# A change to a kernel

A Trainium2 kernel in Tile for eight cores. Each change is traced through the code before it is run; then its result is given, and at the end why.

## The inputs

From the reference program:

~~~python
kernel_name = 'mk_adaln_d1_jaxref_r4_a8c630'
_drawn_inputs = setup_float32
def setup_float32(seed: int=0):
    np.random.seed(seed)
    _w = jnp.asarray
    def _L0_attn_setup():
        import jax, jax.numpy as jnp
        import numpy as np
        B, S, DIM = (2, 512, 256)
        H, DH = (16, 64)
        WIN = 128
        key = jax.random.key(0)
        k1, k2, k3 = jax.random.split(key, 3)
        x = jax.random.normal(k1, (B, S, DIM), dtype=jnp.float32)
        Wqkv = jax.random.normal(k2, (DIM, 3 * H * DH), dtype=jnp.float32) * DIM ** (-0.5)
        Wout = jax.random.normal(k3, (H * DH, DIM), dtype=jnp.float32) * (H * DH) ** (-0.5)
        return {'x': x, 'Wqkv': Wqkv, 'Wout': Wout}
    _L0_attn_in = _L0_attn_setup()
    def _L0_ffn_setup():
        import math
        import jax, jax.numpy as jnp
        import numpy as np
        B, L, D, FF, E, K = (4, 512, 256, 1024, 8, 2)
        CAPACITY_FACTOR = 1.25
        T = B * L
        CAP = math.ceil(CAPACITY_FACTOR * T * K / E)
        key = jax.random.key(0)
        ks = jax.random.split(key, 7)
        return {'h': jax.random.normal(ks[0], (B, L, D), dtype=jnp.float32), 'gate_w': 0.02 * jax.random.normal(ks[1], (E, D), dtype=jnp.float32), 'gate_b': jnp.zeros((E,), dtype=jnp.float32), 'W1': 0.02 * jax.random.normal(ks[2], (E, D, FF), dtype=jnp.float32), 'b1': jnp.zeros((E, FF), dtype=jnp.float32), 'W2': 0.02 * jax.random.normal(ks[3], (E, FF, D), dtype=jnp.float32), 'b2': jnp.zeros((E, D), dtype=jnp.float32)}
    _L0_ffn_in = _L0_ffn_setup()
    _L0_c = _w((lambda *s: np.random.randn(*s).astype(np.float32) * 0.05)(2, 256))
    _L0_wmod = _w((lambda *s: np.random.randn(*s).astype(np.float32) * 0.05)(256, 6 * 256) * 256 ** (-0.5))
    _d = {'L0_attn_x': _L0_attn_in['x'], 'L0_attn_Wqkv': _L0_attn_in['Wqkv'], 'L0_attn_Wout': _L0_attn_in['Wout'], 'L0_ffn_gate_w': _L0_ffn_in['gate_w'], 'L0_ffn_gate_b': _L0_ffn_in['gate_b'], 'L0_ffn_W1': _L0_ffn_in['W1'], 'L0_ffn_b1': _L0_ffn_in['b1'], 'L0_ffn_W2': _L0_ffn_in['W2'], 'L0_ffn_b2': _L0_ffn_in['b2'], 'L0_c': _L0_c, 'L0_wmod': _L0_wmod}
    _x0 = _d['L0_attn_x']
    _d['L0_attn_x'] = jax.random.normal(jax.random.fold_in(jax.random.key(0), 1), (2, 2048, 256), dtype=_x0.dtype)
    del _x0
    return _d
def setup_float32(seed=0):
    import zlib
    import numpy as np
    out = dict(_drawn_inputs(seed))
    spreads = {'L0_ffn_gate_b': (0.0, 0.8), 'L0_ffn_b1': (0.0, 0.8), 'L0_ffn_b2': (0.0, 0.8)}
    factors = {'L0_ffn_gate_w': 5.811, 'L0_ffn_W1': 7.522, 'L0_ffn_W2': 6.024}
    for name, (base, spread) in spreads.items():
        noise = np.random.default_rng([zlib.crc32(name.encode()), seed]).standard_normal(out[name].shape)
        drawn = base * np.exp(spread * noise) if base else spread * noise
        out[name] = jnp.asarray(drawn.astype(out[name].dtype))
    for name, factor in factors.items():
        out[name] = (out[name] * factor).astype(out[name].dtype)
    return out
def setup_inputs():
    return {k: jnp.asarray(v).astype(jnp.bfloat16) for k, v in setup_float32(0).items()}
~~~

## The kernel

This version passes the check below. Parts that the changes do not touch are left out, as marked.

~~~python
import concourse.bass as bass
import concourse.tile as tile
from concourse import mybir
BF = mybir.dt.bfloat16
HF = mybir.dt.float16
F32 = mybir.dt.float32
U32 = mybir.dt.uint32
I32 = mybir.dt.int32
ACTF = mybir.ActivationFunctionType
ALU = mybir.AluOpType
AX = mybir.AxisListType
ENG = mybir.EngineType
# ... lines 13 to 18 left out
def kernel(tc, ins, outs):
# ... lines 20 to 28 left out
    with tc.sbuf_pool(name="const", bufs=1) as cp, tc.sbuf_pool(name="work", bufs=2) as wp, \
            tc.psum_pool(name="ps", bufs=1) as pp:
        bufs = {"s": 3, "a": 4, "acc": 1}
        def psum(tag, shape, dt, name):
            return pp.tile(shape, dt, name=name, tag=tag, bufs=bufs[tag])
# ... lines 34 to 36 left out
        x_mine = lambda i: x[0, bass.ds(q_s * 512 + i * 256, 256), :].rearrange("(n p) d -> p n d", p=128)
        nc.sync.dma_start(out=x_sb[:, 1:3, :], in_=x_mine(0))
        nc.sync.dma_start(out=x_sb[:, 0, :], in_=x[0, bass.ds(hs, 128), :])
# ... lines 40 to 58 left out
        b2n = cp.tile([128, 256], BF, name="b2n")
        nc.gpsimd.memset(b2n[:], 0.0)
        nc.sync.dma_start(out=b2n[0:8, :], in_=b2[:, :])
        w1_sb = cp.tile([128, 8, 2, 1024], BF, name="w1_sb")
        w2_sb = cp.tile([128, 8, 8, 256], BF, name="w2_sb")
        for e in range(8):
            nc.sync.dma_start(out=w1_sb[:, e], in_=W1[e].rearrange("(k p) f -> p k f", p=128))
            nc.sync.dma_start(out=w2_sb[:, e], in_=W2[e].rearrange("(k p) d -> p k d", p=128))
# ... lines 67 to 70 left out
        wps_ = psum("s", [128, 512], F32, "warm")
        def warm(n):
            for i in range(n):
                nc.tensor.matmul(wps_[:], lhsT=wz[:, 0:128], rhs=wz[:], start=True, stop=True)
        warm(6)
# ... lines 76 to 79 left out
        nc.gpsimd.affine_select(out=ident[:], in_=ones_f[:], compare_op=ALU.is_equal, fill=0.0, base=0,
# ... lines 81 to 84 left out
        nc.gpsimd.affine_select(out=tri_b[:], in_=ones_b[:], compare_op=ALU.is_ge, fill=0.0, base=0,
                                pattern=[[1, 128]], channel_multiplier=-1)
        iota8 = cp.tile([128, 8], F32, name="iota8")
        nc.gpsimd.iota(iota8[:], pattern=[[1, 8]], base=0, channel_multiplier=0, allow_small_or_imprecise_dtypes=True)
        iotaS = cp.tile([128, 512], HF, name="iotaS")
        nc.gpsimd.iota(iotaS[:], pattern=[[1, 512]], base=1, channel_multiplier=0, allow_small_or_imprecise_dtypes=True)
        iota1 = cp.tile([128, 256], HF, name="iota1")
        nc.gpsimd.iota(iota1[:], pattern=[[1, 256]], base=1, channel_multiplier=0, allow_small_or_imprecise_dtypes=True)
# ... lines 93 to 98 left out
        nc.vector.tensor_copy(flag[:], ptab[:, bass.ds(pid_v, 1)])
# ... lines 100 to 104 left out
        nc.vector.tensor_copy(ltm[:], lt_i[:].rearrange("p j r -> p (j r)")[:, bass.ds(pid_v * 8, 8)])
        fmask = cp.tile([128, 1], F32, name="fmask")
        nc.vector.tensor_scalar(out=fmask[:], in0=flag[:], scalar1=-1.0, scalar2=1e30, op0=ALU.add, op1=ALU.mult)
# ... lines 108 to 118 left out
        nc.scalar.activation(out=ce[:], in_=cT[:], func=ACTF.Exp, scale=-1.0)
        nc.vector.tensor_scalar(out=ce[:], in0=ce[:], scalar1=1.0, scalar2=None, op0=ALU.add)
        nc.vector.reciprocal(out=ce[:], in_=ce[:])
        sc = cp.tile([128, 2], F32, name="sc")
        nc.vector.tensor_tensor(out=sc[:], in0=cT[:], in1=ce[:], op=ALU.mult)
# ... lines 124 to 126 left out
        def mod_cols(m0, m1):
            modp = psum(side[0], [128, 512], F32, "modp")
            for m in range(m0, m1):
# ... lines 130 to 133 left out
            nc.vector.tensor_copy(modT[:].rearrange("p a b -> p (a b)")[:, m0:m1], modp[:, m0:m1])
# ... lines 135 to 143 left out
        def gate(g, m):
            shape = list(m.shape)
            sg = wp.tile(shape, F32, name="sg%d" % shape[1], bufs=1)
            nc.vector.tensor_scalar(out=sg[:], in0=m, scalar1=0.0, scalar2=2.0, op0=ALU.is_ge, op1=ALU.mult)
            yield
            mag = wp.tile(shape, F32, name="mag%d" % shape[1], bufs=1)
            nc.vector.scalar_tensor_tensor(out=mag[:], in0=sg[:], scalar=-1.0, in1=m, op0=ALU.add, op1=ALU.mult)
# ... lines 151 to 153 left out
            nc.vector.scalar_tensor_tensor(out=g, in0=sg[:], scalar=-1.0, in1=mag[:], op0=ALU.add, op1=ALU.mult)
# ... lines 155 to 164 left out
        def ln1(blocks, between=lambda: None):
            n = len(blocks)
            lo, hi = min(blocks), max(blocks) + 1
            rs1 = wp.tile([128, n], F32, name="rs1%d" % lo)
            nc.scalar.activation(out=rs1[:], in_=mv1[:, lo:hi, 1], func=ACTF.Ln, bias=eps_t[:, 0:1])
            nc.scalar.activation(out=rs1[:], in_=rs1[:], func=ACTF.Exp, scale=-0.5)
# ... lines 171 to 174 left out
            nmr = wp.tile([128, 1], F32, name="nmr")
            last = blocks[-1]
            nc.vector.scalar_tensor_tensor(out=nmr[:], in0=mv1[:, last, 0:1], scalar=-1.0, in1=rs1[:, last - lo:last - lo + 1],
                                           op0=ALU.mult, op1=ALU.mult)
            for i in blocks[:-1]:
                nc.vector.tensor_scalar(out=h_n[:, i, :], in0=x_sb[:, i, :], scalar1=mv1[:, i, 0:1], scalar2=rs1[:, i - lo:i - lo + 1],
                                        op0=ALU.subtract, op1=ALU.mult)
            yield
            nc.scalar.activation(out=h_n[:, last, :], in_=x_sb[:, last, :], func=ACTF.Identity, scale=rs1[:, last - lo:last - lo + 1],
                                 bias=nmr[:, 0:1])
            i0, i1 = lo, hi
            for k in range(2):
# ... lines 187 to 192 left out
                if k == 0:
                    nc.scalar.activation(out=dst, in_=src, func=ACTF.Identity, scale=ca1[:, k:k + 1], bias=sa[:, k:k + 1])
                else:
                    nc.vector.tensor_scalar(out=dst, in0=src, scalar1=ca1[:, k:k + 1], scalar2=sa[:, k:k + 1],
                                            op0=ALU.mult, op1=ALU.add)
                yield
        def first_mod():
            for _ in mod_cols(0, 4):
                pass
            nc.vector.tensor_scalar(out=ca1[:], in0=modT[:, 1, :], scalar1=1.0, scalar2=None, op0=ALU.add)
            warm(5)
            stats1((3, 4))
        def emit(g, n=1000):
            for _ in range(n):
                if next(g, "end") == "end":
# ... lines 208 to 213 stand in the diff
        nc.gpsimd.memset(v_sb[:, :, :, 64:65], 1.0)
        nc.gpsimd.tensor_scalar(out=v_sb[:, 0, :, 64:65], in0=v_sb[:, 0, :, 64:65], scalar1=flag[:, 0:1], scalar2=None,
                                op0=ALU.mult)
        def v_half(j, hf):
            yield "psum"
            ps = psum(side[0], [128, 512], F32, "vps")
            for k in range(2):
                nc.tensor.matmul(ps[:], lhsT=hT[:, k, j * 128:(j + 1) * 128],
                                 rhs=wqkv_sb[:, k, 2048 + hf * 512:2048 + (hf + 1) * 512], start=(k == 0), stop=(k == 1))
            yield
            dst = v_sb[:, j, hf * 8:hf * 8 + 8, 0:64]
            src = ps[:].rearrange("p (h d) -> p h d", d=64)
            if j == 0 and hf == 0:
                nc.vector.tensor_scalar(out=dst, in0=src, scalar1=flag[:, 0:1], scalar2=None, op0=ALU.mult)
            elif j == 0:
                nc.scalar.activation(out=dst, in_=src, func=ACTF.Identity, scale=flag[:, 0:1])
            elif hf == 0:
                nc.vector.tensor_copy(dst, src)
            else:
                nc.scalar.copy(out=dst, in_=src)
            yield
        def qk_pair(hf, p):
# ... lines 236 to 240 left out
            nc.scalar.copy(out=qT[:, p, q0:q0 + 256], in_=ps[:, 0:256])
# ... lines 242 to 248 left out
        def attn_scores(hf, p):
# ... lines 250 to 256 left out
            pt = wp.tile([128, 2, 2, 2, 128], HF, name="pt", bufs=4)
            for h in range(2):
                nc.scalar.activation(out=pt[:, h].rearrange("p b c d -> p (b c d)"), in_=pss[h][:], func=ACTF.Exp, scale=0.125)
            for b in range(2):
                sgn = 1 if b == 0 else -1
                nc.gpsimd.affine_select(out=pt[:, :, :, b, :], in_=pt[:, :, :, b, :], compare_op=ALU.is_ge, fill=0.0,
                                        base=(-1 if b == 0 else 0), pattern=[[0, 2], [0, 2], [-sgn, 128]],
                                        channel_multiplier=sgn)
            return pt
        def attn_av(hf, p, pt):
# ... lines 267 to 274 left out
            o = wp.tile([128, 2, 128], HF, name="o", bufs=4)
            nc.vector.tensor_tensor(out=o[:].rearrange("q i (h d) -> q i h d", d=64),
                                    in0=ops[:, :, :, 0:64], in1=rec.to_broadcast([128, 2, 2, 64]), op=ALU.mult)
            return o
        def attn_tr(hf, p, o):
# ... lines 280 to 282 left out
            oT = wp.tile([128, 256], HF, name="oT", bufs=4)
# ... lines 284 to 290 left out
        def sums_in_range(hf):
            rec = rec_all[:, hf].rearrange("p a b c -> p (a b c)")
            cl = wp.tile([128, 32], F32, name="cl", bufs=1)
            nc.vector.tensor_scalar(out=cl[:], in0=rec, scalar1=1.0 / 32768.0, scalar2=64.0, op0=ALU.max, op1=ALU.min)
            yield
            eq = wp.tile([128, 32], F32, name="eq", bufs=1)
            nc.vector.tensor_tensor(out=eq[:], in0=cl[:], in1=rec, op=ALU.is_equal)
            yield "psum"
            ps = psum("a", [1, 32], F32, "okp")
            nc.tensor.matmul(ps[:], lhsT=one_c[:], rhs=eq[:], start=True, stop=True)
            yield
# ... lines 302 to 311 stand in the diff
            ptt = wp.tile([128, 512], HF, name="ptt", tag="ohw2", bufs=1)
            o = wp.tile([128, 2, 128], F32, name="so", tag="yb", bufs=1)
            col = wp.tile([128, 4], F32, name="col", bufs=1)
            mx, rc = col[:, 0:2], col[:, 2:4]
            nc.tensor.matmul(acc[:].rearrange("p a b -> p (a b)"), lhsT=wz[:, 0:128], rhs=wz[:], start=True, stop=True)
            qp = wp.tile([128, 256], HF, name="qp", bufs=1)
            kp = wp.tile([128, 384], HF, name="kp", bufs=1)
            vp = wp.tile([128, 3, 130], HF, name="vp", bufs=1)
            wo = wp.tile([128, 256], HF, name="wo", bufs=1)
            with tc.For_i(0, 8) as p:
                nc.vector.tensor_copy(qp[:], qT[:, bass.ds(p, 1), hf * 256:hf * 256 + 256].rearrange("r o d -> r (o d)"))
                nc.vector.tensor_copy(kp[:], kT[:, bass.ds(p, 1), hf * 256:hf * 256 + 384].rearrange("r o d -> r (o d)"))
                nc.vector.tensor_copy(vp[:], v_sb[:].rearrange("p b h d -> p b (h d)")[:, 2 * hf:2 * hf + 3, bass.ds(p * 130, 130)])
                nc.vector.tensor_copy(wo[:], woutg[:, bass.ds(p, 1), :].rearrange("p o d -> p (o d)"))
                for i in range(2):
# ... lines 327 to 334 left out
                    if kb == 0:
                        nc.vector.tensor_scalar(out=s3[:, :, 0:128], in0=s3[:, :, 0:128], scalar1=fmask[:, 0:1], scalar2=None, op0=ALU.add)
                    for base, sgn in ((-1, 1), (128, -1)):
                        nc.gpsimd.affine_select(out=s3, in_=s3, compare_op=ALU.is_ge, fill=-1e30, base=base,
                                                pattern=[[0, 2], [sgn, 256]], channel_multiplier=-sgn)
                    nc.vector.tensor_reduce(out=mx, in_=s3, op=ALU.max, axis=AX.X)
                    nc.vector.tensor_scalar(out=mx, in0=mx, scalar1=-0.125, scalar2=None, op0=ALU.mult)
                    for h in range(2):
                        nc.scalar.activation(out=s3[:, h, :], in_=s3[:, h, :], func=ACTF.Exp, scale=0.125, bias=mx[:, h:h + 1])
# ... lines 344 to 352 left out
                    nc.vector.tensor_tensor(out=o[:, i, :].rearrange("p (h d) -> p h d", h=2), in0=av[:, :, 0:64],
                                            in1=rc.unsqueeze(2).to_broadcast([128, 2, 64]), op=ALU.mult)
# ... lines 355 to 361 left out
        cstB = cp.tile([128, 8], F32, name="cstB")
        sumB = cp.tile([128, 8], F32, name="sumB")
        b1f = cp.tile([128, 8, 8], F32, name="b1f")
        gb_b = cp.tile([128, 256], F32, name="gb_b")
        cbR = cp.tile([128, 256], F32, name="cbR")
        sbR = cp.tile([128, 256], F32, name="sbR")
        woutg = cp.tile([128, 8, 256], HF, name="woutg")
        ga_b = cp.tile([128, 256], F32, name="ga_b")
        def prep_ga():
            yield "psum"
            yield from mod_cols(4, 12)
            nc.vector.tensor_scalar(out=cb1[:], in0=modT[:, 4, :], scalar1=1.0, scalar2=None, op0=ALU.add)
# ... lines 374 to 378 left out
            nc.vector.tensor_scalar(out=cbR[:], in0=gp[:, 256:512], scalar1=1.0, scalar2=None, op0=ALU.add)
            yield
            yield from gate(ga_b[:], gp[:, 0:256])
        def prep_sb():
# ... lines 383 to 386 left out
            nc.vector.tensor_copy(sbR[:], gp[:, 0:256])
            yield
        def prep_gb():
            yield "psum"
            gp = psum(side[0], [128, 512], F32, "gp")
            mod_rows(gp, 0, 5)
            yield
            yield from gate(gb_b[:], gp[:, 0:256])
        def prep_gate():
            gwTf = wp.tile([128, 2, 8], F32, name="gwTf", bufs=1)
            sbB = wp.tile([128, 2, 128], F32, name="sbB", bufs=1)
# ... lines 398 to 408 left out
            for k in range(2):
                nc.vector.tensor_scalar(out=gwm[:, k, :], in0=gwTf[:, k, :], scalar1=cb1[:, k:k + 1], scalar2=None, op0=ALU.mult)
            yield "psum"
            ps2 = psum(side[0], [128, 512], F32, "cstp")
            for k in range(2):
                nc.tensor.matmul(ps2[:, 0:8], lhsT=sbB[:, k, :], rhs=gwTf[:, k, :], start=(k == 0), stop=(k == 1))
            for k in range(2):
                nc.tensor.matmul(ps2[:, 8:16], lhsT=ones_f[:], rhs=gwm[:, k, :], start=(k == 0), stop=(k == 1))
            yield
            nc.vector.tensor_tensor(out=cstB[:], in0=ps2[:, 0:8], in1=gbias[:], op=ALU.add)
            nc.vector.tensor_copy(sumB[:], ps2[:, 8:16])
            yield
# ... lines 421 to 426 stand in the diff
            bl = slice(2 * hf, 2 * hf + 2)
            for i in range(2):
                nc.vector.tensor_tensor(out=x1[:, 2 * hf + i, :], in0=acc[:, i, :], in1=x_sb[:, 1 + 2 * hf + i, :], op=ALU.add)
                yield
            st = wp.tile([128, 2, 6], F32, name="st")
            for i in range(2):
                nc.vector.bn_stats(out=st[:, i, :], in_=x1[:, 2 * hf + i, :])
                yield
            for i in range(2):
                nc.vector.bn_aggr(out=mv2[:, 2 * hf + i, :], in_=st[:, i, :])
            yield "psum"
            tq = psum("a", [128, 512], F32, "tq")
            for i in range(2):
                for k in range(2):
                    nc.tensor.transpose(tq[:, (2 * i + k) * 128:(2 * i + k + 1) * 128], x1[:, 2 * hf + i, k * 128:(k + 1) * 128], ident[:])
            yield
            nc.scalar.activation(out=rs2[:, bl], in_=mv2[:, bl, 1], func=ACTF.Ln, bias=eps_t[:, 0:1])
            x1T = wp.tile([128, 512], F32, name="x1T", bufs=1)
            nc.scalar.copy(out=x1T[:], in_=tq[:])
            yield
            nc.scalar.activation(out=rs2[:, bl], in_=rs2[:, bl], func=ACTF.Exp, scale=-0.5)
            yield "psum"
            lp = psum("a", [128, 512], F32, "lp")
            for i in range(2):
                for k in range(2):
# ... lines 452 to 474 stand in the diff
        slot = cp.tile([128, 4, 2], F32, name="slot")
        prb = cp.tile([128, 4, 2], F32, name="prb")
        cc_ = [cp.tile([128, 3, 24], F32, name="cc%d" % h) for h in range(2)]
        nb = [cp.tile([128, 2, 8], I32, name="nb%d" % h) for h in range(2)]
        incs = {}
        done = set()
        def routing(hf):
            bl = slice(2 * hf, 2 * hf + 2)
            for i in range(2 * hf, 2 * hf + 2):
                nc.vector.max(out=m8[:, i, :], in_=lg[:, i, :])
            yield
            for i in range(2 * hf, 2 * hf + 2):
                nc.vector.max_index(out=ix[:, i, :], in_max=m8[:, i, :], in_values=lg[:, i, :])
            yield
            nc.vector.tensor_tensor(out=oh[:, bl, 0:2, :], in0=ix[:, bl, 0:2].unsqueeze(3).to_broadcast([128, 2, 2, 8]),
                                    in1=iota8[:].unsqueeze(1).unsqueeze(1).to_broadcast([128, 2, 2, 8]), op=ALU.is_equal)
            yield
            nc.vector.tensor_tensor(out=oh[:, bl, 2, :], in0=oh[:, bl, 0, :], in1=oh[:, bl, 1, :], op=ALU.add)
            yield "psum"
            ps = psum("a", [128, 512], F32, "cps")
            f = lambda i: oh[:, 2 * hf + i].rearrange("p c e -> p (c e)")
            nc.tensor.matmul(ps[:, 48:72], lhsT=ones_b[:], rhs=f(0), start=True, stop=False)
            nc.tensor.matmul(ps[:, 48:72], lhsT=ones_b[:], rhs=f(1), start=False, stop=True)
            nc.tensor.matmul(ps[:, 0:24], lhsT=tri_b[:], rhs=f(0), start=True, stop=True)
            nc.tensor.matmul(ps[:, 24:48], lhsT=ones_b[:], rhs=f(0), start=True, stop=False)
            nc.tensor.matmul(ps[:, 24:48], lhsT=tri_b[:], rhs=f(1), start=False, stop=True)
            yield
            yield
            cc = cc_[hf]
            nc.vector.tensor_copy(cc[:].rearrange("p i f -> p (i f)"), ps[:, 0:72])
            yield
            n_e = cc[:, 2, 16:24]
            nc.vector.tensor_scalar(out=nb[hf][:, 0, :], in0=n_e, scalar1=1.0, scalar2=None, op0=ALU.max)
            inc = incs[hf] = wp.tile([128, 8], F32, name="inc")
            nc.vector.tensor_tensor_scan(out=inc[:], data0=n_e, data1=zero8[:], initial=0.0, op0=ALU.add, op1=ALU.add)
            yield
            nc.vector.tensor_tensor(out=nb[hf][:, 1, :], in0=inc[:], in1=n_e, op=ALU.subtract)
            done.add(hf)
            yield
        def places(hf):
            bl = slice(2 * hf, 2 * hf + 2)
            cc, inc = cc_[hf], incs[hf]
            nc.vector.tensor_tensor(out=inc[:], in0=inc[:], in1=cc[:, 2, 16:24], op=ALU.subtract)
            yield
            sl = wp.tile([128, 2, 8], F32, name="sl")
            nc.vector.tensor_tensor(out=sl[:], in0=cc[:, 0:2, 16:24], in1=inc[:].unsqueeze(1).to_broadcast([128, 2, 8]), op=ALU.add)
            yield
            sl2 = wp.tile([128, 2, 2, 8], F32, name="sl2")
            nc.vector.tensor_tensor(out=sl2[:], in0=sl[:].unsqueeze(2).to_broadcast([128, 2, 2, 8]), in1=oh[:, bl, 0:2, :], op=ALU.mult)
            yield
            nc.vector.tensor_reduce(out=slot[:, bl, :], in_=sl2[:], op=ALU.add, axis=AX.X)
            yield
        def probs():
            ex = wp.tile([128, 4, 8], F32, name="ex", bufs=1)
            nc.vector.tensor_tensor(out=ex[:], in0=m8[:], in1=m8[:, :, 0:1].to_broadcast([128, 4, 8]), op=ALU.subtract)
            yield
            nc.scalar.activation(out=ex[:], in_=ex[:], func=ACTF.Exp)
            yield
            yield
            se = wp.tile([128, 4, 1], F32, name="se", bufs=1)
            nc.vector.tensor_reduce(out=se[:], in_=ex[:], op=ALU.add, axis=AX.X)
            yield
            nc.vector.reciprocal(out=se[:], in_=se[:])
            yield
            nc.vector.tensor_tensor(out=prb[:], in0=ex[:, :, 0:2], in1=se[:].to_broadcast([128, 4, 2]), op=ALU.mult)
            yield
        ybT = [cp.tile([128, 2, 768], BF, name="ybT%d" % h) for h in range(2)]
        ytiles = []
        engs = {"pe": (nc.tensor, ENG.PE), "act": (nc.scalar, ENG.Activation), "dve": (nc.vector, ENG.DVE)}
        one_i = cp.tile([1, 2], I32, name="one_i")
        nc.vector.memset(one_i[:], 1)
        nc.vector.memset(one_i[:, 1:2], 256)
        why = "constants, or counts and bases of 256 tokens"
        consts = {key: nc.values_load_multi_w_load_instructions(one_i[0:1, :], engines=[et], min_val=1, max_val=256,
                                                                skip_runtime_bounds_check_because=why)[1]
                  for key, (_, et) in engs.items()}
        def y_psum(tag):
# ... lines 552 to 557 stand in the diff
            if waiting and not psum_ok:
                return
            waiting.clear()
            while chain:
                try:
                    if next(chain[0]):
                        waiting.append(1)
                    return
                except StopIteration:
                    chain.pop(0)
        class Experts:
            def __init__(self, rates):
                self.rates = rates
                self.shp, self.ns, self.base, self.posr = {}, {}, {}, {}
                self.ohe, self.xg, self.hm = {}, {}, {}
            def load(self, hf):
                self.posr[hf] = wp.tile([128, 2, 8], F32, name="posr")
                nc.vector.tensor_tensor(out=self.posr[hf][:], in0=cc_[hf][:, 0:2, 16:24], in1=oh[:, 2 * hf:2 * hf + 2, 2, :], op=ALU.mult)
                ld = lambda r, et, lo, hi: nc.values_load_multi_w_load_instructions(
                    nb[hf][0:1, r, :], engines=[et], min_val=lo, max_val=hi, skip_runtime_bounds_check_because=why)[1]
                self.ns[hf] = {key: ld(0, engs[key][1], 1, 256) for key in ("dve", "pe", "act")}
                self.base[hf] = ld(1, ENG.Activation, 0, 512)
            def pick(self, e):
                for key in ("dve", "pe", "act"):
                    eng = engs[key][0]
                    one, step = consts[key]
                    n = self.ns[e // 8][key][e % 8]
                    r = (e % 4) * 2
                    self.shp[key, e] = eng.shape_register(r)
                    if key == "act":
                        eng.move_shape([self.shp[key, e]], [[(one, n)]])
                    elif key == "pe":
                        self.shp["pe0", e] = eng.shape_register(r + 1)
                        eng.move_shape([self.shp[key, e], self.shp["pe0", e]], [[(one, n)], [(0, n)]])
                    else:
                        self.shp["dve2", e] = eng.shape_register(r + 1)
                        eng.move_shape([self.shp[key, e], self.shp["dve2", e]], [[(one, n)], [(step, 2), (one, n)]])
                sdve = self.shp["dve", e]
                self.ohe[e] = []
                for i in range(2):
                    o = wp.tile([128, 256], BF, name="ohe%d" % i, bufs=3)
                    nc.vector.tensor_scalar(out=o[:].shape_from_register(sdve), in0=iota1[:].shape_from_register(sdve),
                                            scalar1=self.posr[e // 8][:, i, e % 8:e % 8 + 1], scalar2=None, op0=ALU.is_equal)
                    self.ohe[e].append(o)
            def gather(self, e):
                hf, spe = e // 8, self.shp["pe", e]
                ps = psum("a", [128, 2, 256], F32, "xps")
                ohe = self.ohe.pop(e)
                for k in range(2):
                    for i in range(2):
                        nc.tensor.matmul(ps[:, k, :].shape_from_register(spe), lhsT=h2b[:, 2 * hf + i, k * 128:(k + 1) * 128],
                                         rhs=ohe[i][:].shape_from_register(spe), start=(i == 0), stop=(i == 1))
                xg = wp.tile([128, 2, 256], BF, name="xg", bufs=3)
                s2 = self.shp["dve2", e]
                nc.vector.tensor_copy(xg[:].shape_from_register(s2), ps[:].shape_from_register(s2))
                self.xg[e] = xg
            def mm1(self, e, f0):
                spe, sact, sdve2 = self.shp["pe", e], self.shp["act", e], self.shp["dve2", e]
                xg = self.xg[e]
                hm = self.hm.setdefault(e, [])
                for f in (f0, f0 + 2):
                    on_act = f == f0
                    o = psum("s" if on_act else "a", [128, 2, 256], F32, "hps")
                    for j in range(2):
                        for k in range(2):
                            nc.tensor.matmul(o[:, j, :].shape_from_register(spe), lhsT=w1_sb[:, e % 8, k, (f + j) * 128:(f + j + 1) * 128],
                                             rhs=xg[:, k, :].shape_from_register(spe), start=(k == 0), stop=(k == 1 and on_act))
                        if not on_act:
                            c0 = e % 8 * 8 + f + j
                            nc.tensor.matmul(o[:, j, :].shape_from_register(spe), lhsT=b1n[:],
                                             rhs=ident_b[:, c0:c0 + 1].to_broadcast([128, 256]).shape_from_register(self.shp["pe0", e]),
                                             start=False, stop=True)
                    m = wp.tile([128, 2, 256], BF, name="hm%d" % f, bufs=2)
                    if on_act:
                        for j in range(2):
                            nc.scalar.activation(out=m[:, j, :].shape_from_register(sact), in_=o[:, j, :].shape_from_register(sact),
                                                 func=ACTF.Relu, bias=b1f[:, e % 8, f + j:f + j + 1])
                        for _ in range(self.rates[e // 8][0]):
                            fill()
                    else:
                        nc.vector.tensor_scalar(out=m[:].shape_from_register(sdve2), in0=o[:].shape_from_register(sdve2),
                                                scalar1=0.0, scalar2=None, op0=ALU.max)
                        for _ in range(self.rates[e // 8][1]):
                            fill()
                    hm += [m[:, 0, :], m[:, 1, :]]
# ... lines 643 to 655 stand in the diff
                if e + 1 < 16:
                    self.gather(e + 1)
                if e < 16:
                    self.mm1(e, 0)
                for m in mid:
                    m()
                if 0 <= e - 2:
                    self.store(e - 2)
                if 0 <= e - 1:
                    self.mm2(e - 1, 0)
                if e < 16:
                    self.mm1(e, 4)
                if 0 <= e - 1:
                    self.mm2(e - 1, 1)
        every = cp.tile([128, 8, 16], F32, name="every")
        cw = cp.tile([128, 4, 2], F32, name="cw")
        def exchange_counts():
            cnt2 = cp.tile([128, 16], F32, name="cnt2")
            nc.vector.tensor_tensor(out=cnt2[:], in0=cc_[0][:, 2, 0:16], in1=cc_[1][:, 2, 0:16], op=ALU.add)
            with tc.collective(replica_groups=[list(range(8))], shared_outs=[every[:]], sems=1) as cc:
                (recv,) = cc.sems
                inc = cc.remote_dma_broadcast_einops(every[:], cnt2[:], remote_sem=recv, repeat="R p f -> S p R f")
                cc.wait_inc(recv, inc, acquire=[every[:]])
            yield
        def keep_weights():
            base = cp.tile([128, 16], F32, name="base")
            ev2 = cp.tile([128, 16, 8], F32, name="ev2")
            nc.vector.tensor_tensor(out=ev2[:], in0=every[:].rearrange("p r f -> p f r"),
                                    in1=ltm[:].unsqueeze(1).to_broadcast([128, 16, 8]), op=ALU.mult)
            yield
            nc.vector.tensor_reduce(out=base[:], in_=ev2[:], op=ALU.add, axis=AX.X)
            yield
            base1 = cp.tile([128, 16], F32, name="base1")
            nc.vector.tensor_tensor(out=base1[:], in0=base[:], in1=cc_[0][:, 2, 0:16], op=ALU.add)
            pos = cp.tile([128, 4, 16], F32, name="pos")
            for hf, b in ((0, base), (1, base1)):
                nc.vector.tensor_tensor(out=pos[:, 2 * hf:2 * hf + 2, :], in0=cc_[hf][:, 0:2, 0:16],
                                        in1=b[:].unsqueeze(1).to_broadcast([128, 2, 16]), op=ALU.add)
                yield
            nc.vector.scalar_tensor_tensor(out=pos[:], in0=pos[:], scalar=CAP, in1=oh[:, :, 0:2, :].rearrange("p i c e -> p i (c e)"),
                                           op0=ALU.is_le, op1=ALU.mult)
            yield
            nc.vector.tensor_reduce(out=cw[:], in_=pos[:].rearrange("p i (c e) -> p i c e", c=2), op=ALU.add, axis=AX.X)
            yield
            nc.vector.tensor_tensor(out=cw[:], in0=cw[:], in1=prb[:], op=ALU.mult)
# ... lines 701 to 703 left out
        def slots(hf):
            if hf == 0:
                late["ohs"] = cp.tile([128, 2, 2, 2, 512], BF, name="ohs", tag="kT")
            ohs_ = late["ohs"]
            for i in range(2):
                for ch in range(2):
                    nc.gpsimd.tensor_scalar(out=ohs_[:, hf, i, ch, :], in0=iotaS[:], scalar1=slot[:, 2 * hf + i, ch:ch + 1], scalar2=None,
                                            op0=ALU.is_equal)
                    yield
        def diagonals(hf):
            if hf == 0:
                late["diag"] = wp.tile([128, 4, 2, 128], BF, name="diag", tag="ohw", bufs=1)
            diag = late["diag"]
            for i in range(2):
                for ch in range(2):
                    b = 2 * hf + i
                    nc.vector.tensor_scalar(out=diag[:, b, ch, :], in0=ident_b[:], scalar1=cw[:, b, ch:ch + 1], scalar2=None, op0=ALU.mult)
                yield
        def weights(hf):
            ohs_, diag = late["ohs"], late["diag"]
            for j in range(2):
# ... lines 725 to 732 left out
                nc.scalar.copy(out=ohT[hf][:, 2 * j:2 * j + 2, :], in_=wps[:])
                yield
        res = [cp.tile([128, 2, 256], BF, name="res%d" % h) for h in range(2)]
        def combine(hf):
            yb = wp.tile([128, 4, 256], BF, name="yb", bufs=1)
            for j in range(2):
                yt = psum("a", [128, 2, 256], BF, "ytp")
                for s in range(2):
                    for k in range(2):
                        q = 2 * j + s
                        nc.tensor.transpose(yt[:, s, k * 128:(k + 1) * 128], ybT[hf][:, k, q * 128:(q + 1) * 128], ident_b[:])
                yield
                nc.vector.tensor_tensor(out=yb[:, 2 * j:2 * j + 2, :], in0=yt[:], in1=gb_b[:].unsqueeze(1).to_broadcast([128, 2, 256]), op=ALU.mult)
                yield
            yield
            for i in range(2):
# ... lines 749 to 753 left out
                nc.vector.tensor_tensor(out=res[hf][:, i, :], in0=ps[:], in1=x1[:, 2 * hf + i, :], op=ALU.add)
                yield
        of = out[:, :, :].rearrange("b s d -> (b s) d").rearrange("(r i p) d -> p r i d", r=8, p=128)
        def send(hf, work=()):
            fin = cp.tile([128, 2, 8, 256], BF, name="fin%d" % hf, tag="wqkv_sb" if hf == 0 else "kq")
            with tc.collective(replica_groups=[list(range(8))], shared_outs=[fin[:, 0], fin[:, 1]], sems=2) as cc:
                for w in work:
                    emit(w)
                incs = [cc.remote_dma_broadcast_einops(fin[:, i], res[hf][:, i, :], remote_sem=cc.sems[i], repeat="R p f -> S p R f")
                        for i in range(2)]
                for i in range(2):
                    cc.wait_inc(cc.sems[i], incs[i], acquire=[fin[:, i]])
            for i in range(2):
                nc.sync.dma_start(out=of[:, :, 2 * hf + i, :], in_=fin[:, i])
        for j in (1, 2, 0):
            for h in range(2):
                emit(v_half(j, h))
# ... lines 771 to 777 stand in the diff
                    fill(psum_ok or t >= 9 or side[0] == "acc")
            def project(u):
                hf, p = seq[u]
                if p == 0:
                    accs[hf] = psum("acc", [128, 2, 256], F32, "acc")
                attn_proj(p, oTs.pop(u), accs[hf])
# ... lines 784 to 789 stand in the diff
                    chain.extend([post(0, accs[0]), routing(0)])
                rest(True)
            if t - 2 in pts:
                os_[t - 2] = attn_av(*seq[t - 2], pts.pop(t - 2))
                rest()
# ... lines 795 to 800 stand in the diff
                project(t - 4)
            rest(True)
        ex = Experts(((1, 2), (1, 1)))
        qk_pair(0, 0)
        side[0] = "acc"
        chain.extend([prep_ga(), ln1((3, 4)), v_half(3, 0), v_half(3, 1), v_half(4, 0), v_half(4, 1), prep_gate(), prep_sb()])
        for t in range(9):
            if t == 4:
                side[0] = "a"
            at(t, 1 if t < 6 else 2)
            if 2 <= t:
                nc.gpsimd.tensor_tensor(out=woutg[:, t - 2, :], in0=wout_sb[:, t - 2, :], in1=ga_b[:], op=ALU.mult)
# ... lines 813 to 838 stand in the diff
        ex.pick(2)
        ex.gather(1)
        ex.mm1(0, 0)
        at(17, 0)
        chain.append(sums_in_range(1))
# ... lines 844 to 860 stand in the diff
        ex.load(1)
        ex.step(6)
        ex.step(7)
        while chain:
            fill()
        chain.extend([keep_weights(), diagonals(0), weights(0)])
        ex.step(8)
        ex.step(9)
        chain.extend([combine(0), diagonals(1), weights(1)])
        for g in range(10, 17):
            ex.step(g)
            if g == 14:
                send(0)
        while chain:
            fill()
        ex.store(15)
        send(1, [combine(1)])
        order.__exit__(None, None, None)
~~~

## The check

Each version is built for the chip and then run in the instruction-level simulator with its race detector on. The run must end, and the outputs must be finite and agree with the reference within bounds. A version can fail by a data race, a semaphore race, a deadlock, NaN or inf, wrong values, a read of memory that it has not written, or a refusal by the build. The simulator fills memory that was never written with NaN and refuses most reads of bytes that still belong to an earlier tile. Tile gives a tile its slot at its first write; tiles of one tag take their slots in the order in which the code first writes them, while other ready work may be reordered; a deadlock over slots is found when the kernel is built.

## Change 1, to the kernel above

~~~diff
--- before.py
+++ after.py
@@ -208,6 +208,7 @@
                     return
         stats1((1, 2, 0))
         emit(ln1((1, 2, 0), first_mod))
+        warm(4)
         qT = cp.tile([128, 8, 512], HF, name="qT", tag="kq")
         kT = cp.tile([128, 8, 640], HF, name="kT", tag="kT")
         v_sb = cp.tile([128, 5, 16, 65], HF, name="v_sb")
@@ -302,10 +303,8 @@
             ok = wp.tile([1, 1], I32, name="ok")
             nc.vector.tensor_reduce(out=ok[:], in_=ps[:], op=ALU.min, axis=AX.X)
             yield
-            yield
             oks[hf] = nc.values_load_multi_w_load_instructions(ok[0:1, 0:1], min_val=0, max_val=128,
                                                                skip_runtime_bounds_check_because="a count of 128 rows")[1][0]
-            yield
         def attend_safe(hf, acc):
             bank, bank2 = [psum("s", [128, 512], F32, "bank%d" % i) for i in range(2)]
             ss = wp.tile([128, 512], F32, name="ss", tag="ohw", bufs=1)
@@ -421,6 +420,7 @@
         x1 = cp.tile([128, 4, 256], F32, name="x1")
         mv2 = cp.tile([128, 4, 2], F32, name="mv2")
         rs2 = cp.tile([128, 4], F32, name="rs2")
+        mb2 = cp.tile([128, 4], F32, name="mb2")
         h2b = cp.tile([128, 4, 256], BF, name="h2b")
         lg = cp.tile([128, 4, 8], F32, name="lg")
         def post(hf, acc):
@@ -452,23 +452,28 @@
                     nc.tensor.matmul(lp[:, i * 8:i * 8 + 8], lhsT=x1T[:, (2 * i + k) * 128:(2 * i + k + 1) * 128], rhs=gwm[:, k, :],
                                      start=(k == 0), stop=(k == 1))
             yield
-            mb = wp.tile([128, 2], F32, name="mb")
-            nc.vector.scalar_tensor_tensor(out=mb[:], in0=mv2[:, bl, 0], scalar=-1.0, in1=rs2[:, bl], op0=ALU.mult, op1=ALU.mult)
+            nc.vector.scalar_tensor_tensor(out=mb2[:, bl], in0=mv2[:, bl, 0], scalar=-1.0, in1=rs2[:, bl], op0=ALU.mult, op1=ALU.mult)
             cs = wp.tile([128, 2, 8], F32, name="cs")
             for i in range(2):
-                nc.vector.scalar_tensor_tensor(out=cs[:, i, :], in0=sumB[:], scalar=mb[:, i:i + 1], in1=cstB[:], op0=ALU.mult, op1=ALU.add)
+                nc.vector.scalar_tensor_tensor(out=cs[:, i, :], in0=sumB[:], scalar=mb2[:, 2 * hf + i:2 * hf + i + 1], in1=cstB[:], op0=ALU.mult, op1=ALU.add)
             yield
             for i in range(2):
                 nc.vector.scalar_tensor_tensor(out=lg[:, 2 * hf + i, :], in0=lp[:, i * 8:i * 8 + 8], scalar=rs2[:, 2 * hf + i:2 * hf + i + 1],
                                                in1=cs[:, i, :], op0=ALU.mult, op1=ALU.add)
             yield
-        def modulate(hf):
-            for i in range(2 * hf, 2 * hf + 2):
-                hm_ = wp.tile([128, 256], F32, name="hmod", bufs=1)
+        def modulate(i, on_dve):
+            hm_ = wp.tile([128, 256], F32, name="hmod", bufs=2)
+            if on_dve:
                 nc.vector.scalar_tensor_tensor(out=hm_[:], in0=x1[:, i, :], scalar=mv2[:, i, 0:1], in1=cbR[:], op0=ALU.subtract, op1=ALU.mult)
                 yield
                 nc.vector.scalar_tensor_tensor(out=h2b[:, i, :], in0=hm_[:], scalar=rs2[:, i:i + 1], in1=sbR[:], op0=ALU.mult, op1=ALU.add)
-                yield
+            else:
+                nc.scalar.activation(out=hm_[:], in_=x1[:, i, :], func=ACTF.Identity, scale=rs2[:, i:i + 1], bias=mb2[:, i:i + 1])
+                yield
+                nc.gpsimd.tensor_tensor(out=hm_[:], in0=hm_[:], in1=cbR[:], op=ALU.mult)
+                yield
+                nc.gpsimd.tensor_tensor(out=h2b[:, i, :], in0=hm_[:], in1=sbR[:], op=ALU.add)
+            yield
         m8 = cp.tile([128, 4, 8], F32, name="m8")
         ix = cp.tile([128, 4, 8], U32, name="ix")
         oh = cp.tile([128, 4, 3, 8], BF, name="oh")
@@ -552,6 +557,8 @@
             y = psum(tag, [128, 2, 256], F32, "y_" + tag)
             nc.tensor.matmul(y[:].rearrange("p a b -> p (a b)"), lhsT=wz[:, 0:128], rhs=wz[:], start=True, stop=True)
             ytiles.append(y)
+        def ytile(e):
+            return ytiles[0 if e % 2 == 0 or e == 1 else 1]
         chain = []
         waiting = []
         def fill(psum_ok=True):
@@ -643,13 +650,13 @@
             def mm2(self, e, k):
                 spe, hm = self.shp["pe", e], self.hm[e]
                 for f in range(8):
-                    nc.tensor.matmul(ytiles[e % 2][:, k, :].shape_from_register(spe), lhsT=w2_sb[:, e % 8, f, k * 128:(k + 1) * 128],
+                    nc.tensor.matmul(ytile(e)[:, k, :].shape_from_register(spe), lhsT=w2_sb[:, e % 8, f, k * 128:(k + 1) * 128],
                                      rhs=hm[f].shape_from_register(spe), start=(f == 0), stop=False)
-                nc.tensor.matmul(ytiles[e % 2][:, k, :].shape_from_register(spe), lhsT=b2n[:, k * 128:(k + 1) * 128],
+                nc.tensor.matmul(ytile(e)[:, k, :].shape_from_register(spe), lhsT=b2n[:, k * 128:(k + 1) * 128],
                                  rhs=ident_b[:, e % 8:e % 8 + 1].to_broadcast([128, 256]).shape_from_register(self.shp["pe0", e]),
                                  start=False, stop=True)
             def store(self, e):
-                nc.scalar.copy(out=ybT[e // 8][:, :, bass.ds(self.base[e // 8][e % 8], 256)], in_=ytiles[e % 2][:])
+                nc.scalar.copy(out=ybT[e // 8][:, :, bass.ds(self.base[e // 8][e % 8], 256)], in_=ytile(e)[:])
             def step(self, e, mid=()):
                 if e + 2 < 16:
                     self.pick(e + 2)
@@ -771,7 +778,7 @@
         seq = [(hf, p) for hf in range(2) for p in range(8)]
         pts, os_, oTs, accs = {}, {}, {}, {}
         N = len(seq)
-        def at(t, n):
+        def at(t, n, mid=lambda: None):
             ns = [n] * 4 if isinstance(n, int) else list(n)
             def rest(psum_ok=False):
                 for _ in range(ns.pop(0)):
@@ -784,6 +791,8 @@
             if t + 1 < N:
                 qk_pair(*seq[t + 1])
                 if t == 11:
+                    while chain:
+                        fill()
                     project(7)
                     with tc.If(oks[0] < 128, preferred_fallthrough_block=True):
                         attend_safe(0, accs[0])
@@ -795,6 +804,7 @@
             if t < N:
                 pts[t] = attn_scores(*seq[t])
                 rest()
+            mid()
             if t - 3 in os_:
                 oTs[t - 3] = attn_tr(*seq[t - 3], os_.pop(t - 3))
             if t - 4 in oTs:
@@ -813,26 +823,18 @@
         nc.gpsimd.tensor_tensor(out=woutg[:, 7, :], in0=wout_sb[:, 7, :], in1=ga_b[:], op=ALU.mult)
         while chain:
             fill()
-        at(9, 0)
         chain.append(sums_in_range(0))
-        at(10, (1, 1, 1, 1))
+        at(9, (0, 0, 0, 1))
+        at(10, (1, 1, 1, 0))
+        at(11, (2, 0, 1, 3))
+        m0, m1 = modulate(0, False), modulate(1, True)
+        at(12, (1, 1, 0, 2))
+        emit(m1, 1)
+        at(13, (2, 1, 1, 1), lambda: emit(m0, 2))
+        at(14, (1, 1, 1, 1), lambda: emit(m0))
+        at(15, (0, 0, 0), lambda: (emit(m1), ex.load(0), ex.pick(0), ex.pick(1)))
         while chain:
             fill()
-        at(11, (2, 0, 1, 2))
-        mod0 = modulate(0)
-        at(12, (1, 1, 0, 2))
-        emit(mod0, 1)
-        at(13, (2, 1, 1, 1))
-        emit(mod0, 1)
-        at(14, (1, 0, 1, 1))
-        emit(mod0, 1)
-        at(15, (0, 0, 2))
-        emit(mod0)
-        while chain:
-            fill()
-        ex.load(0)
-        ex.pick(0)
-        ex.pick(1)
         ex.gather(0)
         y_psum("a")
         at(16, 0)
@@ -844,17 +846,19 @@
         ex.mm1(0, 4)
         at(18, 0)
         def guard():
-            while chain:
-                fill()
-            at(19, 0)
             with tc.If(oks[1] < 128, preferred_fallthrough_block=True):
                 attend_safe(1, accs[1])
             p1 = post(1, accs[1])
-            emit(p1, 2)
-            chain.extend([p1, routing(1), modulate(1), places(0), places(1), probs(), exchange_counts(), slots(0), slots(1), prep_gb()])
-        ex.step(1, [guard])
+            emit(p1, 1)
+            chain.extend([p1, routing(1), modulate(2, False), modulate(3, False), places(0), places(1), probs(), exchange_counts(),
+                          slots(0), slots(1), prep_gb()])
+        ex.step(1, [lambda: at(19, 0)])
+        while chain:
+            fill()
+        ex.step(2, [guard])
+        ex.step(3)
         y_psum("acc")
-        for g in range(2, 6):
+        for g in range(4, 6):
             ex.step(g)
         while 1 not in done:
             fill()
~~~

### Trace

1. Hunks in order.
- `warm(4)` after `emit(ln1(...))`: four more matmuls into `wps_`, tag "s".
- `sums_in_range`: two bare `yield`s go, one before and one after the `oks[hf]` load.
- `mb2` [128,4] F32 is added to the const pool and replaces the work tile `mb` in `post`.
- `modulate(i, on_dve)` now does one block. Its second form runs on ScalarE and GpSimd. `hmod` gets 2 slots.
- `ytile(e)`: index 0 for even e and for e = 1, otherwise index 1. Used in `mm2` and `store`.
- `at` gains `mid`, and at t == 11 a drain of the chain.
- The schedule of at(9) to at(15) changes. `ex.load(0)` and both picks move into the `mid` of at(15), ahead of the drain.
- `guard` moves from step 1 to step 2; `at(19, 0)` becomes the mid of step 1; `y_psum("acc")` moves behind step 3.

2. `warm(4)`. It writes `wps_` with `start=True, stop=True` from `wz`, as `warm(5)` does within `first_mod`. Could a later "s" tile already hold the slot? The scores and `bank` tiles come later in the code, so one that takes this slot waits for the release of `wps_`. Nothing reads the result. Closed.

3. `sums_in_range(0)` now joins the chain before at(9). Does it read `rec_all[:, 0]` before its last pair is written? at(9) has ns (0,0,0,1), and its only fill is the closing `rest(True)`, after `attn_av(*seq[7], ...)`. The sums for p = 7 are therefore emitted first (the lines writing `rec_all` are left out). Fill 1 does `cl`, and at(10) with (1,1,1,0) does `eq`, the matmul and `ok`. In at(11) the new `while chain: fill()` runs the register load and exhausts the generator. `oks[0]` is set before `tc.If(oks[0] < 128, ...)`. Closed.

4. `mb2`. It is written by `post` at `mb2[:, bl]`, read there by `2 * hf + i`, and read by `modulate` as `bias=mb2[:, i:i + 1]`. The value is -mean*rs, so Identity gives (x1 - mean)*rs, and after the GpSimd multiply and add `h2b` is the same quantity as in the VectorE form. The GpSimd multiply and add have SBUF operands only (`hm_`, `cbR`, `sbR`, `h2b`), which is legal for an engine without PSUM access. Closed on legality; timing follows in step 6.

5. Fill counting, since `ex.load(0)` now precedes the drain. The chain from t == 11 is `[post(0, accs[0]), routing(0)]`, started empty after the drain.
- `post` yields: two x1 adds (1, 2), two bn_stats (3, 4), bn_aggr with "psum" (5), `tq` (6), Ln and `x1T` (7), Exp with "psum" (8), `lp` (9), `mb2` and `cs` (10), `lg` (11).
- `routing` yields: max (12, the same fill that ends `post`), max_index (13), `oh` (14), the sum with "psum" (15), `cps` matmuls (16), the bare yield (17), `cc` copy (18), `nb[hf][:, 0, :]` and `inc` (19), `nb[hf][:, 1, :]` and `done.add` (20).

A "psum" yield costs no extra fill here, because `psum_ok or t >= 9` is true.

6. Fills given by the schedule.
- at(11, (2, 0, 1, 3)) takes all four rests, the first after the extend: 6 in all, ending at `tq`.
- at(12, (1, 1, 0, 2)): 10 in all, so `mb2` is written. `emit(m1, 1)` then reads `x1` and `mv2`, both written.
- at(13, (2, 1, 1, 1)): three rests give 14, then `emit(m0, 2)` reads `rs2` (fill 8) and `mb2` (fill 10), both written. The last rest gives 15.
- at(14, (1, 1, 1, 1)): 18 before its mid, 19 after.
- at(15, (0, 0, 0)): t + 1 = 16 is not below N, so three rests of zero fills. The mid runs with the chain at 19.

7. Does `ex.load(0)` find everything written at 19? `posr` reads `cc_[0]` (fill 18) and `oh` (fill 15): written. `ld(0, ...)` reads `nb[0][0:1, 0, :]`, from fill 19: written. `self.base[hf] = ld(1, ENG.Activation, 0, 512)` reads `nb[0][0:1, 1, :]`. Its only writer, `nc.vector.tensor_tensor(out=nb[hf][:, 1, :], in0=inc[:], in1=n_e, op=ALU.subtract)`, is fill 20.

That fill comes only in the `while chain: fill()` after at(15). `nb` is created as a `cp.tile` and the printed lines hold no memset of it. In traced order the load is therefore before the write; dependency tracking orders the later write behind the read and does not turn it round. In the old order, `while chain: fill()` stood before `ex.load(0)`, which covered this.

8. Could another line supply the missing fill? `emit(m0, ...)` and `emit(m1)` advance their own generators and not the chain. `ex.load` and `ex.pick` contain no `fill`. `attn_scores`, `attn_av`, `attn_tr`, `attn_proj` and `qk_pair` have lines left out; their printed lines call no `fill`. The count stays 19 against 20 needed.

9. Effect: the eight bases of half 0 come from bytes never written. The tile has its slot through row 0, so no earlier tile or build check need stop it. The values are then offsets in `bass.ds(self.base[e // 8][e % 8], 256)` on a 768-wide `ybT`. The simulator meets the unwritten read at the register load itself, or at the latest an offset out of bounds at `store(0)`.

10. `ytile`. Step 2 stores 0 from index 0, then `mm2(1)` writes index 0; step 3 stores 1, then `mm2(2)`; step 4 stores 2, then `mm2(3)` uses index 1, which `y_psum("acc")` appended after step 3. From there parity alternates. Store precedes rewrite each time. Closed.

11. "acc" slot (1 buffer). `accs[1]` is last read by the second x1 add of `p1`. `emit(p1, 1)` issues the first add, and the second comes in the fills of `mm1(2, 4)` in step 2. `y_psum("acc")` comes after step 3, so every accessor precedes it. Closed.

12. `guard` in step 2. The fills of `mm1(0, 4)` and of `mm1(1, 0)` in step 1 finish `sums_in_range(1)`, so `oks[1]` exists, and at(19) has done project(15). Closed.

13. `h2b[2]` and `h2b[3]` before `gather(8)` in step 7. After `done` holds 1, two modulates of three yields need six fills. Step 6 gives 3 + 3 by rates (1, 2). Exactly enough.

14. Weighing. One fault is found, and it depends on no schedule: the ScalarE register load of `nb[0][0:1, 1, :]` comes one fill before its only write. The other moved reads close. The reservation is the left-out lines of the attention helpers, should one of them call `fill`. The forecast is a read of memory never written.

Verdict before the run: it reads memory that it has not written, or goes out of bounds (chance of passing: 10 in 100).

### Result

The version read memory that it had not written, or went out of bounds.

~~~text
concourse.bass_interp.WorkerFailure: Worker process crashed during simulation: 1 (exit code 1), 2 (exit code 1), 3 (exit code 1), 4 (exit code 1), 5 (exit code 1), 6 (exit code 1), 7 (exit code 1), 8 (exit code 1)
Worker 1 raised RuntimeError: Attempt to read data for sbuf tensor nb0_296 (id: 73) accessed memory that's uninitialized
(The other workers' errors are in this exception's `raised`, and on stderr.)
~~~

## Trying a fix

Step 7 found it: `nb0_296` is `nb[0]`, uninitialized in row 1, which `ex.load(0)` reads at 19 fills against 20. The schedule must supply the missing fill before that `mid`. Half 1 needs none, since `while 1 not in done` guards `ex.load(1)`.

~~~diff
--- before.py
+++ after.py
@@ -833,5 +833,5 @@
         at(13, (2, 1, 1, 1), lambda: emit(m0, 2))
         at(14, (1, 1, 1, 1), lambda: emit(m0))
-        at(15, (0, 0, 0), lambda: (emit(m1), ex.load(0), ex.pick(0), ex.pick(1)))
+        at(15, (0, 1, 0), lambda: (emit(m1), ex.load(0), ex.pick(0), ex.pick(1)))
         while chain:
             fill()
~~~

The rest after `attn_scores` at t = 15 now issues fill 20, the subtraction into `nb[0][:, 1, :]`, and `mid()` follows it, so all reads of `ex.load(0)` have earlier writers. The fill allocates no tile, and the next drain only ends `routing(0)`. The risk is a second fault that the early stop hid, in the moved guard, `ytile` or the exact six fills before `gather(8)`; all of these recount as sound. Chance of passing: 88 in 100.

The patched version passed the check.

The pass confirms that fill 20 before the `mid` cures the unwritten read, with no order beyond need and no part of the change given up; the last drain only ends `routing(0)`. The patched version was not run on a chip. "the exact six fills before `gather(8)`" is false: fills 23 to 28 belong to step 6, and `h2b[3]` is written in fill 26, leaving two to spare. No run tested `ytile` or the moved guard alone.

## Why change 1 failed

The rule is that of dependency tracking: a read binds to the writes traced before it, and a later write is ordered behind the read. In the kernel before the change, `while chain: fill()` stood before `ex.load(0)`, so both rows were written. A chip would be harmed too (not run): the bases would be stale bytes used in `bass.ds(self.base[e // 8][e % 8], 256)`, with the runtime bounds check skipped.

The trace in hindsight. The forecast was right, by the real cause. Steps 5 to 7 decided it, and their counts hold. Step 13 is false in its count, though its closure holds: `emit(p1, 1)` and the fills of steps 2 to 5 make 1 + 3 + 6 + 6 + 6 = 22, `done` holds 1 in fill 20, and so `while 1 not in done` does nothing and two of the six fills are spent before step 6. `h2b[3]` is written in fill 26 of the 28 granted before `gather(8)`, two to spare rather than exactly enough. Step 9 left open whether the fault shows at the register load or at `store(0)`; the message names the tile that the load reads, so the load met it. Step 14 kept a doubt about left-out attention helpers calling `fill`; the failure at 19 and the pass with one fill more fit the count without such calls. The pass of the patched version supports the closures of steps 10 to 13 in the simulator.

To carry over. When a change moves a read, such as a register load, ahead of a drain of generator work that writes what it reads, count the yields up to the last of those writes and compare with the fills granted before the read.
